# A change to a kernel

A Trainium2 kernel in raw Bass. Each change is traced through the code before it is run; then its result is given, and at the end why.

## The inputs

The reference program's inputs, by name, type and shape:

~~~text
x: float32 [16, 100, 512]
ctx_1024: float32 [16, 361, 256]
L0_xattn_Wq: float32 [512, 2048]
L0_xattn_Wk: float32 [256, 2048]
L0_xattn_Wv: float32 [256, 2048]
L0_xattn_Wo: float32 [2048, 512]
L0_xattn_gq: float32 [128]
L0_xattn_gk: float32 [128]
L0_ffn_w_gate: float32 [2048, 512]
L0_ffn_w_up: float32 [2048, 512]
L0_ffn_w_down: float32 [512, 2048]
~~~

## The kernel

This version passes the check below. Parts that the changes do not touch are left out, as marked.

~~~python
import concourse.bass as bass
from concourse import mybir
from contextlib import ExitStack
F32 = mybir.dt.float32
F32R = mybir.dt.float32r
BF16 = mybir.dt.bfloat16
FP8 = mybir.dt.float8e4
ALU = mybir.AluOpType
ACT = mybir.ActivationFunctionType
AX = mybir.AxisListType
P = 128
B, SQ, DIM = 16, 100, 512
SK, CD = 361, 256
H, D = 16, 128
INNER = H * D
FF = 2048
# ... lines 17 to 19 left out
SKP = SK + 1
DC, CC, FC = DIM // P, CD // P, FF // P
HG = 4
NG = H // HG
KW = [121, 120, 120]
KO = [0, 121, 241]
QS = 4
GB = 4
GT = GB * SQ
# ... lines 29 to 34 left out
TT = P
TILES = -(-T // TT)
LAST_TOK = T - TT
def build(nc, x, ctxT, ctx_k, wq, wk, wv, wo, gq, gk, w_ff, ident_in, had_in, out):
# ... lines 39 to 42 left out
    with ExitStack() as top:
        def sbt(ctx, name, shape, dt=F32):
            return ctx.enter_context(nc.sbuf_tensor(name, shape, dt))
        def sem(name):
            return top.enter_context(nc.semaphore(name))
# ... lines 48 to 51 left out
        ident = sbt(top, "ident", [P, P])
# ... lines 53 to 57 left out
        with ExitStack() as ctx:
            weights = {
                "wk_hi": sbt(ctx, "wk_hi", [P, CC, INNER], F32R),
                "wk_lo": sbt(ctx, "wk_lo", [P, CC, INNER], F32R),
                "wv": sbt(ctx, "wv_sb", [P, CC, INNER]),
# ... lines 63 to 68 stand in the diff
            attention(nc, sbt, sem, passed, weights, ident, rq_all, neg_half, asums, w127, d_q, d_o, d_first, ctxT, ctx_k, w_ff,
                      q_dram, rk_dram, o_dram, o_in, wt_dram)
        feed_forward(nc, sbt, sem, passed, ident, neg_half, w127, o_in, d_o, d_first, x, wo, had_in, o_dram, wt_dram, out)
def wait(eng, sem, count):
    if not (isinstance(count, int) and count <= 0):
        eng.wait_ge(sem, count)
def held(eng, value):
    return value if isinstance(value, int) else eng.snap(value)
def apart(eng, passed):
    eng.sem_inc(passed, 1)
def query_factors(nc, rq_all, neg_half, g, part):
    rows = rq_all[:, bass.ds(g * GB, GB), 2 * part:2 * part + 2]
    return nc.gpsimd.tensor_tensor(rows, rows, neg_half[0:SQ, :].unsqueeze(2).to_broadcast([SQ, GB, 2]), op=ALU.pow)
# ... lines 82 to 87 stand in the diff
        sb = lambda name, shape, dt=F32: sbt(ctx, name, shape, dt)
        s = sem
        wq_hi, wq_lo = sb("wq_hi", [P, DC, INNER], F32R), sb("wq_lo", [P, DC, INNER], F32R)
        stage = sb("stage", [P, 2, DC * QW])
        x_in = sb("x_in", [SQ, GB, DIM])
        xn = sb("xn", [SQ, GB, DIM])
        st, mv = sb("st", [SQ, GB, 6]), sb("mv", [SQ, GB, 2])
        ve, rstd = sb("ve", [SQ, GB]), sb("rstd", [SQ, GB])
        xT_hi, xT_lo = sb("xT_hi", [P, DC, GT], F32R), sb("xT_lo", [P, DC, GT], F32R)
# ... lines 97 to 100 left out
        q_out = sb("q_out", [P, QS, GT])
        sq = sb("sq1", [P, 2, GT])
# ... lines 103 to 119 stand in the diff
        for j in range(4):
            cols = slice(j * QW, (j + 1) * QW)
            pieces.append((wq.rearrange("(c p) n -> p c n", p=P)[:, :, cols], wq_hi[:, :, cols], wq_lo[:, :, cols]))
# ... lines 123 to 128 stand in the diff
        SPLIT_AT = {0: 1, 2: 2, 4: 3, 8: 4, 10: 5}
        sp_passed, pe_passed, dve_passed = (passed[e] for e in ("sp", "pe", "dve"))
        LOAD_AT = {0: 0, 3: 1, 7: 2, 10: 3}
        SUM_AT = {3: 0, 4: 1, 6: 2, 7: 3, 10: 4, 11: 5, 13: 6, 14: 7}
        block = ctx.enter_context(nc.Block())
        @block.sync
        def _(sp):
# ... lines 136 to 138 left out
            sp.dma_start(ident[:], ident_in).then_inc(d_id, 16)
            sp.dma_start(gqk[:], gq.rearrange("(p a) -> p a", a=1)).then_inc(d_g, 16)
            sp.dma_start(gk_sb[:], gk.rearrange("(p a) -> p a", a=1)).then_inc(d_g, 16)
            def load_piece(i):
                wait(sp, used[i % 2], i // 2)
                sp.dma_start(staged(i), pieces[i][0]).then_inc(d_st[i % 2], 16)
            def load_ff(g, c):
                src = w_ff[bass.ds(held(sp, g - 1), 1), c].rearrange("a p n -> p (a n)")
                wait(sp, used[c % 2], held(sp, g * 2 + (1 + c // 2)))
                apart(sp, sp_passed)
                sp.dma_start(stage[:, c % 2, :], src).then_inc(d_st[c % 2], 16)
            for i in range(4):
                load_piece(i)
            def group(g, last):
# ... lines 153 to 158 left out
                for h in range(H):
# ... lines 160 to 162 left out
                    if isinstance(g, int) and g == 0:
                        if h in (1, 3):
                            load_piece(4 + h // 2)
                        if h == H - 1:
                            sp.dma_start(wv_sb[:], wv.rearrange("(c p) n -> p c n", p=P)).then_inc(d_wv, 16)
                    elif h in LOAD_AT:
                        load_ff(g, LOAD_AT[h])
            group(0, False)
            with sp.Fori(1, G - 1) as g:
# ... lines 172 to 187 stand in the diff
                                        op=ALU.pow).then_inc(g_rstd, 1)
            def low_squares(g, h):
                wait(pool, v_sqhi, g * H + h + 1)
                nc.gpsimd.tensor_tensor(sq_lo[:, h % 2, :], sq[:, h % 2, :], sq_hi[:, h % 2, :].bitcast(F32),
                                        op=ALU.subtract).then_inc(g_sqlo, 1)
            def rms(g, part):
# ... lines 194 to 200 stand in the diff
                    if 6 <= h < 14 and not first:
                        rms(g - 1, h - 6)
# ... lines 203 to 207 left out
        @block.tensor
        def _(pe):
# ... lines 210 to 220 stand in the diff
                if h == 0:
                    wait(pe, v_ms, g)
                for part in (sq_hi, sq_lo):
                    last = nc.tensor.matmul(psS[:, 0:GT], sel[:, P - 1 - h:2 * P - 1 - h], part[:, h % 2, :],
                                            start=(h == 0 and part is sq_hi), stop=(h == H - 1 and part is sq_lo))
                last.then_inc(p_ss, 1)
            def factors(g):
                wait(pe, v_ms, g + 1)
                wait(pe, v_rq, g)
                apart(pe, pe_passed)
                for b in range(GB):
                    last = nc.tensor.transpose(psR[0:SQ, b, :], ms[:, b * SQ:(b + 1) * SQ], ident[0:H, 0:H])
# ... lines 233 to 249 stand in the diff
                    elif not first:
                        squares(g - 1, H - 2 + h)
                    if h == 4 and not first:
# ... lines 253 to 264 left out
        def _(act):
            act.wait_ge(g_const, 1)
            nc.scalar.activation(warm[:], neg_half[:], ACT.Copy)
            act.wait_ge(v_gain, 1)
# ... lines 269 to 274 stand in the diff
                    wait(act, d_st[c % 2], g * 32 + (c // 2 * 16 + 32))
                if i == 0:
                    wait(act, v_asum, g)
                half = stage[:, c % 2, k * FF // 2:(k + 1) * FF // 2]
                total = nc.scalar.activation(half, half, ACT.Abs, accum_out=asum[:, i:i + 1])
# ... lines 280 to 290 stand in the diff
                        high_xT(g + 1)
                    if first and h in SPLIT_AT:
                        split(SPLIT_AT[h])
                    if not first and h in SUM_AT:
                        sum_ff(g, SUM_AT[h])
                    wait(act, p_q, g * H + h + 1)
                    wait(act, d_q[h % QS], g * (H // QS * 16) + h // QS * 16)
# ... lines 298 to 315 stand in the diff
                nc.vector.tensor_reduce(asums[:, bass.ds(g - 1, 1)], asum[:], axis=AX.X, op=ALU.add).then_inc(v_asum, 1)
            def statistics(g, batches):
# ... lines 318 to 320 left out
                for b in batches:
                    wait(dve, v_stat, g * GB + b + 1)
                    apart(dve, dve_passed)
                    nc.vector.bn_aggr(mv[:, b, :], st[:, b, :]).then_inc(v_agg, 1)
                if GB - 1 in batches:
                    wait(dve, v_agg, (g + 1) * GB)
                    nc.vector.tensor_scalar(ve[:], mv[:, :, 1], EPS, None, ALU.add).then_inc(v_ve, 1)
            def norm(g, batches):
                wait(dve, g_rstd, g + 1)
                for b in batches:
                    wait(dve, p_xT, (g - 1) * GB + b + 1)
                    nc.vector.tensor_scalar(xn[:, b, :], x_in[:, b, :], mv[:, b, 0:1], rstd[:, b:b + 1],
                                            ALU.subtract, ALU.mult).then_inc(v_xn, 1)
            def factors(g):
                wait(dve, p_rq, g + 1)
                nc.vector.tensor_copy(rq_all[:, bass.ds(g * GB, GB), :], psR[0:SQ, :, :]).then_inc(v_rq, 1)
            def mean_squares(g):
                wait(dve, p_ss, (g + 1) * H)
# ... lines 339 to 348 stand in the diff
                    if h == H - 1 and not last:
                        low_xT(g + 1)
                    if first and h in SPLIT_AT:
                        split(SPLIT_AT[h])
# ... lines 353 to 356 left out
                            norm(g + 1, range(2 * (h - 7), 2 * (h - 7) + 2))
# ... lines 358 to 363 stand in the diff
                        factors(g - 1)
                if not first and not last:
                    sum_pieces(g)
            nc.vector.memset(asums[:], 0.0).then_inc(v_asum, 1)
            statistics(0, range(GB))
# ... lines 369 to 380 stand in the diff
def attention(nc, sbt, sem, passed, weights, ident, rq_all, neg_half, asums, w127, d_stored, d_o, d_first, ctxT, ctx_k, w_ff,
              q_dram, rk_dram, o_dram, o_in, wt_dram):
    wk_hi, wk_lo, wv_sb, sel = (weights[k] for k in ("wk_hi", "wk_lo", "wv", "sel"))
    UQ = HG * SQ
    LEAD = 11
    HEADS, UNITS = B * H, B * NG
    CHUNKS = 3 * WC * FF // DIM
    with ExitStack() as ctx:
# ... lines 389 to 395 stand in the diff
        rq = sb("rq", [SQ, 2, HG])
        k_hi, k_lo = sb("k_hi", [P, NG, HG, SKP], F32R), sb("k_lo", [P, NG, HG, SKP], F32R)
        sq = sb("sq2", [P, 2, SKP])
        sq_hi, sq_lo = sb("sq2_hi", [P, 2, SKP], F32R), sb("sq2_lo", [P, 2, SKP], F32R)
        ms = sb("ms2", [HG, SK])
        ms_sp, rk_sp = sb("ms_sp", [HG * SKR, SK // SKR]), sb("rk_sp", [HG * SKR, SK // SKR])
        rk = sb("rk", [SQ, 2, HG, SK])
        sc = sb("sc", [SQ, 2, SK])
        mx, nb, rs, ri = (sb(n, [SQ, 2]) for n in ("mx", "nb", "rs", "ri"))
        ex, pr = sb("ex", [SQ, 2, SK]), sb("pr", [SQ, 2, SK])
# ... lines 406 to 412 stand in the diff
        w_in, below = sb("w_in", [P, 2, DIM]), sb("below", [P, DIM], BF16)
        w_out = sb("w_out", [P, 2, DIM], FP8)
        psK = [ctx.enter_context(nc.psum_tensor(f"psK{i}", [P, 512], F32)) for i in range(2)]
        psN = ctx.enter_context(nc.psum_tensor("psN", [P, 512], F32))
# ... lines 417 to 420 left out
        d_cT, d_cK, d_ms, d_rs = s("d2_cT"), s("d2_cK"), s("d2_ms"), s("d2_rs")
        d_q, d_rb = ([s(f"d2_{n}{i}") for i in range(2)] for n in ("q", "rb"))
        a_cT, v_cT, a_cK, v_cK, v_zero = s("a2_cT"), s("v2_cT"), s("a2_cK"), s("v2_cK"), s("v2_zero")
        a_q, v_q, v_rq = s("a2_q"), s("v2_q"), s("v2_rq")
        p_k, a_k, v_klo, v_sqhi, g_sqlo = s("p2_k"), s("a2_k"), s("v2_klo"), s("v2_sqhi"), s("g2_sqlo")
        p_ss, v_ms, g_rk, g_rq = s("p2_ss"), s("v2_ms"), s("g2_rk"), s("g2_rq")
# ... lines 427 to 433 stand in the diff
        def real(i, count):
            return not isinstance(i, int) or 0 <= i < count
        def pipeline(eng, unit):
# ... lines 437 to 444 left out
            batch(B - 2, 0)
            batch(B - 1, 1)
            for j in range(2):
# ... lines 448 to 453 stand in the diff
        @block.sync
        def _(sp):
# ... lines 456 to 458 left out
                sp.dma_start(q_in[:, j % 2, :].rearrange("p (h q) -> p h q", q=SQ), src).then_inc(d_q[j % 2], 16)
# ... lines 460 to 466 stand in the diff
                src = [ctx_k[bass.ds(b, 1), KO[i]:KO[i] + KW[i], :].rearrange("a k c -> k (a c)") for i in range(3)]
                wait(sp, v_cK, b)
                for i in range(3):
                    sp.dma_start(cK_in[0:KW[i], i, :], src[i]).then_inc(d_cK, 16)
            def spread_rk(u, slot):
# ... lines 472 to 474 left out
                used = held(sp, u * HG - HG)
# ... lines 476 to 480 left out
                wait(sp, v_max, used)
                sp.dma_start(rk[:, slot, :, :].rearrange("p h k -> p (h k)"),
                             rk_dram[slot:slot + 1, :].to_broadcast([SQ, HG * SK])).then_inc(d_rb[slot], 16)
# ... lines 484 to 518 left out
        def _(pool):
            def low_squares(m, h):
                wait(pool, v_sqhi, m + 1)
                nc.gpsimd.tensor_tensor(sq_lo[:, h % 2, :], sq[:, h % 2, :], sq_hi[:, h % 2, :].bitcast(F32),
                                        op=ALU.subtract).then_inc(g_sqlo, 1)
# ... lines 524 to 531 left out
            def unit(u, b, j, par):
                for h in range(HG):
# ... lines 534 to 537 left out
                        rms(u + 1, 1)
                    if h == 3 and real(u + 2, UNITS):
# ... lines 540 to 546 stand in the diff
            def keys(m, j, h, slot):
                wait(pe, v_klo, m - 1)
                n = 0
                for c in range(CC):
# ... lines 551 to 556 left out
            def squares(m, h, v_ms_count):
                wait(pe, g_sqlo, m + 1)
# ... lines 559 to 564 left out
            def scores(n, u, j, h):
# ... lines 566 to 570 left out
                for i, (w, x) in enumerate(((q_hi, k_hi), (q_hi, k_lo), (q_lo, k_hi))):
                    last = nc.tensor.matmul(psS[0:SQ, 0:SKP], w[:, j % 2, cols], x[:, j, h, :],
                                            start=(i == 0), stop=(i == 2))
                last.then_inc(p_s, 1)
# ... lines 575 to 580 stand in the diff
                last.then_inc(p_t, 1)
            def gather(u, j, slot, c):
# ... lines 583 to 603 left out
            def unit(u, b, j, par):
                for h in range(HG):
                    n = u * HG + h
                    m = n + LEAD
                    if real(n, HEADS):
                        scores(n, u, j, h)
# ... lines 610 to 616 stand in the diff
                        squares(m - 2, hs, u + (h + LEAD - 2) // HG)
                    if real(n - 2, HEADS):
                        transposes(n - 2, (h - 2) % HG)
                    if h < 2 and real(u - 2, UNITS):
                        values(u - 2, (j - 2) % NG, (2 * h, 2 * h + 1))
                    if h >= 2 and real(u - 1, UNITS):
# ... lines 623 to 631 stand in the diff
            def high_cT(b, slot):
                wait(act, d_cT, b * 16)
                wait(act, p_k, b * H - H)
                nc.scalar.activation(cT_hi[:, slot, :, 0:SK], cT_in[:], ACT.Copy).then_inc(a_cT, 1)
            def high_cK(b, slot):
                wait(act, d_cK, b * 48)
                wait(act, p_z, (b - 1) * NG * CC)
                for i in range(3):
                    nc.scalar.activation(cK_hi[0:KW[i], slot, i, :], cK_in[0:KW[i], i, :], ACT.Copy).then_inc(a_cK, 1)
            def high_q(u, count, j):
                wait(act, d_q[j % 2], count)
                wait(act, p_s, u * HG - HG)
                nc.scalar.activation(q_hi[:, j % 2, :], q_in[:, j % 2, :], ACT.Copy).then_inc(a_q, 1)
# ... lines 645 to 648 left out
            def square_k(m, h):
                wait(act, g_sqlo, m - 1)
                nc.scalar.activation(sq[:, h % 2, :], psK[h % 2][:, 0:SKP], ACT.Square).then_inc(a_k, 1)
# ... lines 652 to 661 left out
            def high_pT(n, u, j, h):
                wait(act, p_t, n + 1)
                if h == 0:
                    wait(act, p_z, (u - 1) * CC)
                nc.scalar.activation(pT_hi[0:KW[0], j % 2, :, h * SQ:(h + 1) * SQ],
                                     psP[0:KW[0], 0:3 * SQ].rearrange("p (i q) -> p i q", q=SQ),
                                     ACT.Copy).then_inc(a_pT, 1)
            def copy_z(u):
                wait(act, p_z, u * CC + 1)
                wait(act, p_v, u)
                nc.scalar.activation(z[:, 0, :], psZ[0][:, 0:UQ], ACT.Copy).then_inc(a_z, 1)
            def copy_o(u, count, j):
                wait(act, p_v, u + 1)
                wait(act, d_o[j % 2], count)
                nc.scalar.activation(o[:, j % 2, :], psV[:, 0:UQ], ACT.Copy).then_inc(a_o, 1)
# ... lines 677 to 683 left out
            def unit(u, b, j, par):
                if real(u - 8, CHUNKS):
                    load_w(u - 8, b - 2, j)
                for h in range(HG):
                    n = u * HG + h
                    m = n + LEAD
# ... lines 690 to 696 stand in the diff
                    if h == 1 and real(u + 1, UNITS):
                        high_q(u + 1, (b * 2 + (j + 1) // 2 + 1) * 16, (j + 1) % NG)
# ... lines 699 to 705 left out
                        exponential(n, j, h)
                    if real(m, HEADS):
# ... lines 708 to 719 stand in the diff
            dve.wait_ge(v_mean, 1)
            for w in range(3):
                for i, factor in enumerate((0.5, -0.5)):
                    nc.vector.tensor_scalar(bounds[:, w * WC:(w + 1) * WC, i], wsc[:, w:w + 1].to_broadcast([P, WC]), factor,
                                            None, ALU.mult).then_inc(v_bounds, 1)
            nc.vector.tensor_scalar(w127[:], wsc[:], 1.0 / 127.0, None, ALU.mult).then_inc(v_bounds, 1)
            def load_bound(piece):
                if isinstance(piece, int):
                    wait(dve, v_bounds, 7)
                nc.vector.tensor_copy(bound[:], bounds[:, bass.ds(piece, 1), :].rearrange("p a i -> p (a i)")
                                      ).then_inc(v_bound, 1)
            def round_w(k, piece, j):
                wait(dve, d_w[j % 2], piece * 32 + (j // 2 * 16 + 16))
                wait(dve, v_bound, piece + 1)
# ... lines 734 to 736 left out
                wait(dve, v_below, k + 1)
                apart(dve, dve_passed)
# ... lines 739 to 745 stand in the diff
                wait(dve, a_cK, b * 3 + 3)
                for i in range(3):
                    last = nc.vector.tensor_tensor(cK_lo[0:KW[i], slot, i, :], cK_in[0:KW[i], i, :],
                                                   cK_hi[0:KW[i], slot, i, :].bitcast(F32), ALU.subtract)
                last.then_inc(v_cK, 1)
            def low_q(u, b, j):
                wait(dve, a_q, u + 1)
                nc.vector.tensor_tensor(q_lo[:, j % 2, :], q_in[:, j % 2, :], q_hi[:, j % 2, :].bitcast(F32),
                                        ALU.subtract).then_inc(v_q, 1)
                nc.vector.tensor_copy(rq[:, j % 2, :], rq_all[:, bass.ds(b, 1), j * HG:(j + 1) * HG]
                                      .rearrange("p a h -> p (a h)")).then_inc(v_rq, 1)
            def low_k(m, j, h):
                wait(dve, a_k, m + 1)
                nc.vector.tensor_tensor(k_lo[:, j, h, :], psK[h % 2][:, 0:SKP], k_hi[:, j, h, :].bitcast(F32),
                                        ALU.subtract).then_inc(v_klo, 1)
            def high_squares(m, h):
                wait(dve, p_ss, m - 1)
                nc.vector.tensor_copy(sq_hi[:, h % 2, :], sq[:, h % 2, :]).then_inc(v_sqhi, 1)
                if early(m):
                    wait(dve, v_sqhi, m + 1)
                    nc.vector.tensor_tensor(sq_lo[:, h % 2, :], sq[:, h % 2, :], sq_hi[:, h % 2, :].bitcast(F32),
                                            ALU.subtract).then_inc(g_sqlo, 1)
            def mean_squares(u):
                wait(dve, p_ss, u * HG + HG)
                wait(dve, d_ms, u * 16)
                nc.vector.tensor_scalar(ms[:], psN[0:HG, 0:SK], 1.0 / D, EPS, ALU.mult, ALU.add).then_inc(v_ms, 1)
            def low_pT(n, j, h):
                wait(dve, a_pT, n + 1)
                nc.vector.tensor_tensor(pT_lo[0:KW[0], j % 2, :, h * SQ:(h + 1) * SQ],
                                        psP[0:KW[0], 0:3 * SQ].rearrange("p (i q) -> p i q", q=SQ),
                                        pT_hi[0:KW[0], j % 2, :, h * SQ:(h + 1) * SQ].bitcast(F32),
                                        ALU.subtract).then_inc(v_pT, 1)
# ... lines 778 to 797 left out
            def copy_z(u):
                wait(dve, p_z, u * CC + 2)
                wait(dve, p_v, u)
                nc.vector.tensor_copy(z[:, 1, :], psZ[1][:, 0:UQ]).then_inc(v_z, 1)
            def unit(u, b, j, par):
                for h in range(HG):
# ... lines 804 to 816 left out
                        low_k(m - 1, *ahead(j, h + LEAD - 1))
                    if real(n, HEADS):
# ... lines 819 to 825 stand in the diff
                    if h == 2 and real(u + 1, UNITS):
                        low_q(u + 1, b + (j + 1) // NG, (j + 1) % NG)
# ... lines 828 to 832 left out
def feed_forward(nc, sbt, sem, passed, ident, neg_half, w127, o_in, d_stored, d_first, x, wo, had_in, o_dram, wt_dram, out):
    HF = FF // 2
    with ExitStack() as ctx:
        sb = lambda name, shape, dt=F32: sbt(ctx, name, shape, dt)
# ... lines 837 to 842 left out
        x_in, xn, xr = (sb(n, [P, DIM]) for n in ("x_in3", "xn3", "xr"))
        x1 = sb("x1", [P, 3, DIM])
        st, mv, ve, rstd = sb("st3", [P, 6]), sb("mv3", [P, 2]), sb("ve3", [P, 1]), sb("rstd3", [P, 1])
        xT_hi, xT_lo = sb("xT3_hi", [P, DC, TT], F32R), sb("xT3_lo", [P, DC, TT], F32R)
        mx4 = sb("mx4", [P, NB])
        mx, am, rc, sq = (sb(n, [P, 2]) for n in ("mx3", "am3", "rc3", "sq3"))
# ... lines 849 to 863 left out
        d_st = [s(f"d3_st{i}") for i in range(6)]
# ... lines 865 to 867 left out
        p_out, p_xT, p_rx, p_q1T, p_gu, p_hT, p_rh, p_q2T, p_down = (
# ... lines 869 to 880 left out
        pool_passed, pe_passed, dve_passed = (passed[e] for e in ("pool", "pe", "dve"))
        block = ctx.enter_context(nc.Block())
        def real(t):
            return not isinstance(t, int) or 0 <= t < TILES
# ... lines 885 to 892 left out
        def _(sp):
            def load_o(t, tok):
                src = o_dram[:, :, bass.ds(tok, TT)].rearrange("h d t -> d h t")
                wait(sp, v_o, min(t + 1, 3) if isinstance(t, int) else 3)
# ... lines 897 to 905 left out
            def store(t, tok):
                dst = out[bass.ds(tok, TT), :]
                wait(sp, g_y, t + 1 if isinstance(t, int) else sp.snap(t + 1))
                sp.dma_start(dst, y[:]).then_inc(d_out, 16)
            for i in range(PIECES):
                if i >= 6:
                    sp.wait_ge(v_w, i - 5)
                sp.dma_start(slots[i % 6].rearrange("p (h n) -> p h n", h=2), wo_v[i]).then_inc(d_st[i % 6], 16)
# ... lines 914 to 918 left out
            for i in range(2):
                sp.wait_ge(d_stored[i], 16 * B * NG // 2)
# ... lines 921 to 935 left out
        def _(pool):
# ... lines 937 to 941 left out
            def low_o(t):
                wait(pool, a_o, t + 2)
                nc.gpsimd.tensor_tensor(o_lo[:], o_in[:], o_hi[:].bitcast(F32), op=ALU.subtract).then_inc(g_o, 1)
            def move_residuals(t):
                wait(pool, g_y, t + 1)
                wait(pool, v_x1, min(t + 3, TILES) if isinstance(t, int) else t + 3)
# ... lines 948 to 977 left out
        def _(pe):
            def out_proj(t, heads):
                if heads[0] == 0:
                    wait(pe, v_o, min(t + 2, 3) if isinstance(t, int) else 3)
# ... lines 982 to 992 left out
            def norm_T(t):
# ... lines 994 to 996 left out
                last.then_inc(p_xT, 1)
# ... lines 998 to 1105 left out
        def _(act):
            def high_o(t):
                wait(act, d_o, t * 16)
                wait(act, v_o, min(t + 1, 3) if isinstance(t, int) else 3)
                wait(act, p_out, t)
                nc.scalar.activation(o_hi[:], o_in[:], ACT.Copy).then_inc(a_o, 1)
            def high_hT(t, n):
# ... lines 1113 to 1115 left out
                nc.scalar.activation(hT_hi[:, n * DC:(n + 1) * DC, :].rearrange("p c t -> p (c t)"),
                                     psT[n % 2][:], ACT.Copy).then_inc(a_hT, 1)
            def high_xT(t):
                wait(act, p_xT, t + 1)
                wait(act, p_rx, t)
                nc.scalar.activation(xT_hi[:].rearrange("p c t -> p (c t)"), psA[:], ACT.Copy).then_inc(a_xT, 1)
            def round1(t):
                wait(act, v_scale[0], 5 * t + 4)
                wait(act, v_q[0], t)
                nc.scalar.activation(mag1[:], psF[:], ACT.Copy, bias=MAGIC, scale=sq[:, 0:1]).then_inc(a_mag[0], 1)
            def round2(t):
                wait(act, v_scale[1], 5 * t + 4)
                wait(act, v_q[1], 2 * t)
                for k in range(2):
                    nc.scalar.activation(mag2[:, k * HF:(k + 1) * HF],
                                         psB[:, k * NB // 2:(k + 1) * NB // 2, :].rearrange("p n j -> p (n j)"), ACT.Copy,
                                         bias=MAGIC, scale=sq[:, 1:2]).then_inc(a_mag[1], 1)
            def copy_q2T(t):
                for k in range(2):
# ... lines 1135 to 1137 left out
                    nc.scalar.activation(q2T[:, k * FC // 2:(k + 1) * FC // 2, :].rearrange("p c t -> p (c t)"),
                                         psTb[k][:, 0:FC // 2 * TT], ACT.Copy).then_inc(a_q2T, 1)
            def copy_q1T(t):
                wait(act, p_q1T, t + 1)
                wait(act, p_gu, t * NB)
                nc.scalar.activation(q1T[:].rearrange("p c t -> p (c t)"), psTb[1][:, 0:DIM], ACT.Copy).then_inc(a_q1T, 1)
            def scale_down(t):
# ... lines 1145 to 1147 left out
                nc.scalar.activation(y[:], psF[:], ACT.Copy, scale=ald[:]).then_inc(a_y, 1)
# ... lines 1149 to 1180 left out
            def high_wo(i):
                act.wait_ge(d_st[i % 6], 16 * (i // 6 + 1))
# ... lines 1183 to 1185 left out
            for k in range(2):
                half = slice(k * H // 2, (k + 1) * H // 2)
                nc.scalar.activation(o_hi[:, half, :], o_in[:, half, :], ACT.Copy).then_inc(a_o, 1)
# ... lines 1189 to 1192 left out
        def _(dve):
            nc.vector.tensor_copy(ident_b[:], ident[:]).then_inc(v_ident, 1)
            for k in range(2):
                half = slice(k * H // 2, (k + 1) * H // 2)
                dve.wait_ge(a_o, k + 1)
                nc.vector.tensor_tensor(o_lo[:, half, :], o_in[:, half, :], o_hi[:, half, :].bitcast(F32),
                                        ALU.subtract).then_inc(v_o, 1)
            for i in range(PIECES):
                dve.wait_ge(a_w, i + 1)
                heads = slice(2 * i, 2 * i + 2)
                nc.vector.tensor_tensor(wo_lo[:, heads, :].rearrange("p h n -> p (h n)"), slots[i % 6],
                                        wo_hi[:, heads, :].rearrange("p h n -> p (h n)").bitcast(F32),
                                        ALU.subtract).then_inc(v_w, 1)
# ... lines 1206 to 1208 left out
            def low_hT(t, n):
                wait(dve, a_hT, t * NB + n + 1)
                nc.vector.tensor_tensor(hT_lo[:, n * DC:(n + 1) * DC, :].rearrange("p c t -> p (c t)"), psT[n % 2][:],
                                        hT_hi[:, n * DC:(n + 1) * DC, :].rearrange("p c t -> p (c t)").bitcast(F32),
                                        ALU.subtract).then_inc(v_hT, 1)
# ... lines 1214 to 1227 left out
            def norm(t):
                wait(dve, g_rs, t + 1)
                wait(dve, v_xr, t * 2)
                nc.vector.tensor_scalar(xn[:], x1[:, 2, :], mv[:, 0:1], rstd[:], ALU.subtract, ALU.mult).then_inc(v_xn, 1)
            def rotate_halves(t):
                wait(dve, v_xn, t + 1)
                wait(dve, p_xT, t)
                for k, op in enumerate((ALU.add, ALU.subtract)):
                    nc.vector.tensor_tensor(xr[:, k * HB:(k + 1) * HB], xn[:, 0:HB], xn[:, HB:], op).then_inc(v_xr, 1)
            def low_xT(t):
                wait(dve, a_xT, t + 1)
                nc.vector.tensor_tensor(xT_lo[:].rearrange("p c t -> p (c t)"), psA[:],
                                        xT_hi[:].rearrange("p c t -> p (c t)").bitcast(F32), ALU.subtract).then_inc(v_xT, 1)
            def scales(i, t, peaks, n, factor, weight):
# ... lines 1242 to 1250 left out
                nc.vector.tensor_scalar(sq[:, c], rc[:, c], 127.0 * norm_n, None, ALU.mult).then_inc(v_scale[i], 1)
# ... lines 1252 to 1266 left out
            def to_int(q, mag, count):
                nc.vector.tensor_scalar(q, mag, MAGIC, 127.0, ALU.subtract, ALU.min).then_inc(count, 1)
# ... lines 1269 to 1338 left out
def kernel(x, ctx_1024, L0_xattn_Wq, L0_xattn_Wk, L0_xattn_Wv, L0_xattn_Wo, L0_xattn_gq, L0_xattn_gk,
# ... lines 1340 to 1344 left out
    ctx = np.asarray(ctx_1024)
# ... lines 1346 to 1363 left out
~~~

## The check

Each version is built for the chip and then run in the instruction-level simulator with its race detector on. The run must end, and the outputs must be finite and agree with the reference within bounds. A version can fail by a data race, a semaphore race, a deadlock, NaN or inf, wrong values, a read of memory that it has not written, or a refusal by the build. The simulator fills memory that was never written with NaN and refuses most reads of bytes that still belong to an earlier tile.

## Change 1, to the kernel above

~~~diff
--- before.py
+++ after.py
@@ -63,6 +63,9 @@
                 "sel": sbt(ctx, "sel", [P, 2 * P - 1], F32R),
                 "cT_in": sbt(ctx, "cT_in", [P, CC, SK]),
                 "cK_in": sbt(ctx, "cK_in", [P, 3, CD]),
+                "cT_hi": sbt(ctx, "cT_hi", [P, 2, CC, SKP], F32R),
+                "cT_lo": sbt(ctx, "cT_lo", [P, 2, CC, SKP], F32R),
+                "ones": sbt(ctx, "ones", [P, P]),
             }
             queries(nc, sbt, sem, passed, weights, ident, rq_all, neg_half, asums, d_q, x, wq, wk, wv, gq, gk, w_ff,
                     ctxT, ctx_k, ident_in, q_dram)
@@ -82,6 +85,7 @@
 def queries(nc, sbt, sem, passed, weights, ident, rq_all, neg_half, asums, d_q, x, wq, wk, wv, gq, gk, w_ff, ctxT,
             ctx_k, ident_in, q_dram):
     wk_hi, wk_lo, wv_sb, sel = (weights[k] for k in ("wk_hi", "wk_lo", "wv", "sel"))
+    cT_in, cT_hi, cT_lo = (weights[k] for k in ("cT_in", "cT_hi", "cT_lo"))
     QW = HG * D
     KWD = INNER // 2
     with ExitStack() as ctx:
@@ -103,17 +107,18 @@
         sq_hi, sq_lo = sb("sq1_hi", [P, 2, GT], F32R), sb("sq1_lo", [P, 2, GT], F32R)
         ms = sb("ms1", [H, GT])
         psQ = [ctx.enter_context(nc.psum_tensor(f"psQ{i}", [P, 512], F32)) for i in range(2)]
-        psX = [ctx.enter_context(nc.psum_tensor(f"psX{i}", [P, DC, SQ], F32)) for i in range(GB)]
+        psX = [ctx.enter_context(nc.psum_tensor(f"psX{c}", [P, 512], F32)) for c in range(DC)]
         psS = ctx.enter_context(nc.psum_tensor("psS1", [P, 512], F32))
         psR = ctx.enter_context(nc.psum_tensor("psR", [P, GB, H], F32))
         d_x = [s(f"d1_x{b}") for b in range(GB)]
-        d_g, d_id, d_wv, d_c = s("d1_g"), s("d1_id"), s("d1_wv"), s("d1_c")
+        d_g, d_id, d_wv, d_c, d_cK = s("d1_g"), s("d1_id"), s("d1_wv"), s("d1_c"), s("d1_cK")
+        a_c = s("a1_c")
         d_st = [s("d1_st0"), s("d1_st1")]
         g_const, g_rstd, g_rq = s("g1_const"), s("g1_rstd"), s("g1_rq")
         v_gain, v_stat, v_agg, v_ve, v_xn = s("v1_gain"), s("v1_stat"), s("v1_agg"), s("v1_ve"), s("v1_xn")
-        a_whi, v_asum = s("a1_whi"), s("v1_asum")
+        a_first, v_first, a_whi, v_asum = s("a1_first"), s("v1_first"), s("a1_whi"), s("v1_asum")
         used = [s("used1_0"), s("used1_1")]
-        p_xT, a_xhi, v_xlo = s("p1_xT"), s("a1_xhi"), s("v1_xlo")
+        p_xT, p_read, a_xhi, v_xlo = s("p1_xT"), s("p1_read"), s("a1_xhi"), s("v1_xlo")
         p_q, a_q, v_sqhi, g_sqlo = s("p1_q"), s("a1_q"), s("v1_sqhi"), s("g1_sqlo")
         p_ss, v_ms, p_rq, v_rq = s("p1_ss"), s("v1_ms"), s("p1_rq"), s("v1_rq")
         pieces = []
@@ -123,6 +128,7 @@
         for j in range(2):
             cols = slice(j * KWD, (j + 1) * KWD)
             pieces.append((wk.rearrange("(c p) n -> p c n", p=P)[:, :, cols], wk_hi[:, :, cols], wk_lo[:, :, cols]))
+        halves = [slice(k * QW // 2, (k + 1) * QW // 2) for k in range(2)]
         def staged(i):
             c = pieces[i][1].shape[1]
             return stage[:, i % 2, :].rearrange("p (c n) -> p c n", c=c)
@@ -172,16 +178,20 @@
                 group(g, False)
             sp.dma_start(weights["cT_in"][:], ctxT[0].rearrange("(c p) k -> p c k", p=P)).then_inc(d_c, 16)
             for i in range(3):
-                sp.dma_start(weights["cK_in"][0:KW[i], i, :], ctx_k[0, KO[i]:KO[i] + KW[i], :]).then_inc(d_c, 16)
+                sp.dma_start(weights["cK_in"][0:KW[i], i, :], ctx_k[0, KO[i]:KO[i] + KW[i], :]).then_inc(d_cK, 16)
             group(G - 1, True)
             sp.wait_ge(d_wv, 16)
-            sp.wait_ge(d_c, 64)
+            sp.wait_ge(d_c, 16)
+            sp.wait_ge(d_cK, 48)
         @block.gpsimd
         def _(pool):
             nc.gpsimd.memset(neg_half[:], -0.5).then_inc(g_const, 1)
             nc.gpsimd.memset(sel[:].bitcast(F32), 0.0).then_inc(g_const, 1)
             pool.wait_ge(g_const, 2)
             nc.gpsimd.memset(sel[:, P - 1:P].bitcast(F32), 1.0).then_inc(g_const, 1)
+            nc.gpsimd.memset(weights["ones"][:], 1.0)
+            for part in (cT_hi, cT_lo):
+                nc.gpsimd.memset(part[:, :, :, SK:SKP].bitcast(F32), 0.0)
             def norm(g):
                 wait(pool, v_ve, g + 1)
                 nc.gpsimd.tensor_tensor(rstd[:], ve[:], neg_half[0:SQ, :].to_broadcast([SQ, GB]),
@@ -194,7 +204,7 @@
                 wait(pool, v_rq, g + 1)
                 query_factors(nc, rq_all, neg_half, g, part).then_inc(g_rq, 1)
             def group(g, first, last):
-                for h in range(H):
+                for h in range(H - 2 if last else H):
                     low_squares(g, h)
                     if h == 5 and not last:
                         norm(g + 1)
@@ -210,11 +220,11 @@
             pe.wait_ge(d_id, 16)
             pe.wait_ge(g_const, 3)
             def transposes(g):
+                wait(pe, v_xlo, g * DC)
                 for b in range(GB):
                     wait(pe, v_xn, g * GB + b + 1)
-                    wait(pe, v_xlo, (g - 1) * GB + b + 1)
                     for c in range(DC):
-                        last = nc.tensor.transpose(psX[b][:, c, :], xn[:, b, c * P:(c + 1) * P], ident[0:SQ, 0:SQ])
+                        last = nc.tensor.transpose(psX[c][:, b * SQ:(b + 1) * SQ], xn[:, b, c * P:(c + 1) * P], ident[0:SQ, 0:SQ])
                     last.then_inc(p_xT, 1)
             def squares(g, h):
                 wait(pe, g_sqlo, g * H + h + 1)
@@ -233,17 +243,24 @@
                 last.then_inc(p_rq, 1)
             def group(g, first, last_group):
                 for h in range(H):
-                    if first and h % HG == 0:
+                    if first and h == 0:
+                        pe.wait_ge(v_first, 1)
+                    elif first and h % HG == 0:
                         pe.wait_ge(used[h // HG % 2], h // HG // 2 + 1)
-                    if h == 0:
-                        wait(pe, v_xlo, (g + 1) * GB)
+                    if first and h == 2:
+                        pe.wait_ge(used[0], 1)
                     wait(pe, a_q, g * H + h - 1)
                     n = 0
                     for c in range(DC):
+                        if h == 0:
+                            wait(pe, v_xlo, g * DC + c + 1)
+                            apart(pe, pe_passed)
                         for w, m in ((wq_hi, xT_hi), (wq_hi, xT_lo), (wq_lo, xT_hi)):
                             last = nc.tensor.matmul(psQ[h % 2][:, 0:GT], w[:, c, h * D:(h + 1) * D], m[:, c, :],
                                                     start=(n == 0), stop=(n == 3 * DC - 1))
                             n += 1
+                        if h == H - 1 and c < DC - 1:
+                            last.then_inc(p_read, 1)
                     last.then_inc(p_q, 1)
                     if h >= 2:
                         squares(g, h - 2)
@@ -269,6 +286,9 @@
             def split(i):
                 act.wait_ge(d_st[i % 2], 16 * (i // 2 + 1))
                 nc.scalar.activation(pieces[i][1], staged(i), ACT.Copy).then_inc(a_whi, 1)
+            def split_first(k):
+                act.wait_ge(d_st[0], 16)
+                nc.scalar.activation(pieces[0][1][:, :, halves[k]], staged(0)[:, :, halves[k]], ACT.Copy).then_inc((a_first, a_whi)[k], 1)
             def sum_ff(g, i):
                 c, k = i // 2, i % 2
                 if k == 0:
@@ -280,11 +300,13 @@
                 if k == 1:
                     total.then_inc(used[c % 2], 1)
             def high_xT(g):
-                for b in range(GB):
-                    wait(act, p_xT, g * GB + b + 1)
-                    if b == 0:
+                wait(act, p_xT, g * GB + GB)
+                for c in range(DC):
+                    if c < DC - 1:
+                        wait(act, p_read, (g - 1) * (DC - 1) + c + 1)
+                    else:
                         wait(act, p_q, g * H)
-                    nc.scalar.activation(xT_hi[:, :, b * SQ:(b + 1) * SQ], psX[b][:], ACT.Copy).then_inc(a_xhi, 1)
+                    nc.scalar.activation(xT_hi[:, c, :], psX[c][:, 0:GT], ACT.Copy).then_inc(a_xhi, 1)
             def group(g, first, last):
                 for h in range(H):
                     if h == H - 1 and not last:
@@ -298,18 +320,25 @@
                     nc.scalar.activation(q_out[:, h % QS, :], psQ[h % 2][:, 0:GT], ACT.Copy, scale=gprod[:])
                     wait(act, g_sqlo, g * H + h - 1)
                     nc.scalar.activation(sq[:, h % 2, :], psQ[h % 2][:, 0:GT], ACT.Square).then_inc(a_q, 1)
-            split(0)
+            split_first(0)
             high_xT(0)
+            split_first(1)
             group(0, True, False)
             with act.Fori(1, G - 1) as g:
                 group(g, False, False)
             group(G - 1, False, True)
+            act.wait_ge(d_c, 16)
+            nc.scalar.activation(cT_hi[:, 0, :, 0:SK], cT_in[:], ACT.Copy).then_inc(a_c, 1)
         @block.vector
         def _(dve):
             def split(i):
                 dve.wait_ge(a_whi, i + 1)
                 nc.vector.tensor_tensor(pieces[i][2], staged(i), pieces[i][1].bitcast(F32),
                                         ALU.subtract).then_inc(used[i % 2], 1)
+            def split_first(k):
+                dve.wait_ge((a_first, a_whi)[k], 1)
+                nc.vector.tensor_tensor(pieces[0][2][:, :, halves[k]], staged(0)[:, :, halves[k]],
+                                              pieces[0][1][:, :, halves[k]].bitcast(F32), ALU.subtract).then_inc((v_first, used[0])[k], 1)
             def sum_pieces(g):
                 for i in range(2):
                     wait(dve, used[i], g * 2 + 3)
@@ -339,10 +368,10 @@
                 wait(dve, p_rq, g)
                 nc.vector.tensor_scalar(ms[:], psS[0:H, 0:GT], D * EPS, None, ALU.add).then_inc(v_ms, 1)
             def low_xT(g):
-                for b in range(GB):
-                    wait(dve, a_xhi, g * GB + b + 1)
-                    nc.vector.tensor_tensor(xT_lo[:, :, b * SQ:(b + 1) * SQ], psX[b][:],
-                                            xT_hi[:, :, b * SQ:(b + 1) * SQ].bitcast(F32),
+                for c in range(DC):
+                    wait(dve, a_xhi, g * DC + c + 1)
+                    nc.vector.tensor_tensor(xT_lo[:, c, :], psX[c][:, 0:GT],
+                                            xT_hi[:, c, :].bitcast(F32),
                                             ALU.subtract).then_inc(v_xlo, 1)
             def group(g, first, last):
                 for h in range(H):
@@ -358,6 +387,11 @@
                     wait(dve, a_q, g * H + h + 1)
                     wait(dve, p_ss, g * H + h - 1)
                     nc.vector.tensor_copy(sq_hi[:, h % 2, :], sq[:, h % 2, :]).then_inc(v_sqhi, 1)
+                    if last and h >= H - 2:
+                        wait(dve, v_sqhi, g * H + h + 1)
+                        wait(dve, g_sqlo, g * H + H - 2)
+                        nc.vector.tensor_tensor(sq_lo[:, h % 2, :], sq[:, h % 2, :], sq_hi[:, h % 2, :].bitcast(F32),
+                                                ALU.subtract).then_inc(g_sqlo, 1)
                     if h == 1 and not first:
                         mean_squares(g - 1)
                     if h == 5 and not first:
@@ -369,12 +403,15 @@
             dve.wait_ge(d_g, 32)
             nc.vector.tensor_tensor(gprod[:], gqk[:], gk_sb[:], ALU.mult).then_inc(v_gain, 1)
             norm(0, range(GB))
-            split(0)
+            split_first(0)
             low_xT(0)
+            split_first(1)
             group(0, True, False)
             with dve.Fori(1, G - 1) as g:
                 group(g, False, False)
             group(G - 1, False, True)
+            dve.wait_ge(a_c, 1)
+            nc.vector.tensor_tensor(cT_lo[:, 0, :, 0:SK], cT_in[:], cT_hi[:, 0, :, 0:SK].bitcast(F32), ALU.subtract)
             mean_squares(G - 1)
             sum_pieces(G - 1)
             factors(G - 1)
@@ -389,7 +426,7 @@
         sb = lambda name, shape, dt=F32: sbt(ctx, name, shape, dt)
         s = sem
         cT_in, cK_in = weights["cT_in"], weights["cK_in"]
-        cT_hi, cT_lo = sb("cT_hi", [P, 2, CC, SKP], F32R), sb("cT_lo", [P, 2, CC, SKP], F32R)
+        cT_hi, cT_lo, ones = (weights[k] for k in ("cT_hi", "cT_lo", "ones"))
         cK_hi, cK_lo = sb("cK_hi", [P, 2, 3, CD], F32R), sb("cK_lo", [P, 2, 3, CD], F32R)
         q_in = sb("q_in", [P, 2, UQ])
         q_hi, q_lo = sb("q_hi", [P, 2, UQ], F32R), sb("q_lo", [P, 2, UQ], F32R)
@@ -406,7 +443,6 @@
         pT_hi, pT_lo = sb("pT_hi", [P, 2, 3, UQ], F32R), sb("pT_lo", [P, 2, 3, UQ], F32R)
         z = sb("z", [P, CC, UQ])
         o = sb("o", [P, 2, UQ])
-        ones = sb("ones", [P, P])
         wsc = sb("wsc", [P, 3])
         bounds = sb("bounds", [P, 3 * WC, 2])
         bound = sb("bound", [P, 2])
@@ -427,7 +463,7 @@
         p_s, v_max, v_nb, a_ex, v_ri, a_pr = s("p2_s"), s("v2_max"), s("v2_nb"), s("a2_ex"), s("v2_ri"), s("a2_pr")
         p_t, a_pT, v_pT = s("p2_t"), s("a2_pT"), s("v2_pT")
         p_z, a_z, v_z, p_v, a_o = s("p2_z"), s("a2_z"), s("v2_z"), s("p2_v"), s("a2_o")
-        g_ones, p_sum, v_mean, v_bounds, v_bound = (s(n) for n in ("g2_ones", "p2_sum", "v2_mean", "v2_bounds", "v2_bound"))
+        p_sum, v_mean, v_bounds, v_bound = (s(n) for n in ("p2_sum", "v2_mean", "v2_bounds", "v2_bound"))
         v_below, v_wt = s("v2_below"), s("v2_wt")
         d_w, d_wt = ([s(f"d2_{n}{i}") for i in range(2)] for n in ("w", "wt"))
         sp_passed, act_passed, dve_passed = (passed[e] for e in ("sp", "act", "dve"))
@@ -448,6 +484,8 @@
                 unit(UNITS + j, B, j, 0)
         def early(m):
             return isinstance(m, int) and m < LEAD - 1
+        def first_batch(b):
+            return isinstance(b, int) and b == 0
         def ahead(j, h):
             return divmod((j * HG + h) % H, HG)
         block = ctx.enter_context(nc.Block())
@@ -460,7 +498,7 @@
             def load_cT(b):
                 b = held(sp, b)
                 src = ctxT[bass.ds(b, 1)].rearrange("a (c p) k -> p (a c) k", p=P)
-                wait(sp, v_cT, b)
+                wait(sp, v_cT, b - 1)
                 sp.dma_start(cT_in[:], src).then_inc(d_cT, 16)
             def load_cK(b):
                 b = held(sp, b)
@@ -540,7 +578,6 @@
                         rms(u + 2, 0)
                     if h == 1 and isinstance(u, int) and 0 <= u < H // 2:
                         query_factors(nc, rq_all, neg_half, G - 1, u).then_inc(g_rq, 1)
-            nc.gpsimd.memset(ones[:], 1.0).then_inc(g_ones, 1)
             pipeline(pool, unit)
         @block.tensor
         def _(pe):
@@ -575,6 +612,8 @@
             def transposes(n, h):
                 wait(pe, a_pr, n + 1)
                 wait(pe, v_pT, n)
+                if isinstance(n, int) and n == 0:
+                    pe.wait_ge(v_zero, 1)
                 for i in range(3):
                     last = nc.tensor.transpose(psP[0:KW[i], i * SQ:(i + 1) * SQ],
                                                pr[:, h % 2, KO[i]:KO[i] + KW[i]], ident[0:SQ, 0:SQ])
@@ -610,7 +649,7 @@
                     if real(m, HEADS):
                         jm, hm = ahead(j, h + LEAD)
                         if jm == 0 and hm == 0:
-                            wait(pe, v_cT, b + 2)
+                            wait(pe, v_cT, b + 1)
                         keys(m, jm, hm, 1 - par if j * HG + h + LEAD >= H else par)
                     if real(m - 2, HEADS):
                         hs = (h + LEAD - 2) % HG
@@ -623,9 +662,7 @@
                         if j == 1 and h == 2:
                             wait(pe, v_cK, b + 1)
                         gather(u - 1, (j - 1) % NG, par if j else 1 - par, h - 2)
-            pe.wait_ge(g_ones, 1)
             nc.tensor.matmul(psV[:, 0:3], ones[:], asums[:], start=True, stop=True).then_inc(p_sum, 1)
-            pe.wait_ge(v_zero, 3)
             pipeline(pe, unit)
         @block.scalar
         def _(act):
@@ -690,7 +727,7 @@
                     jm, hm = ahead(j, h + LEAD)
                     if real(n - 1, HEADS):
                         normalise(n - 1, (h - 1) % HG)
-                    if j == 0 and h == 1 and real(b + 1, B):
+                    if j == 0 and h == 1 and real(b + 1, B) and not first_batch(b + 1):
                         high_cT(b + 1, 1 - par)
                     if j == 2 and h == 0 and real(b + 1, B):
                         high_cK(b + 1, 1 - par)
@@ -708,12 +745,9 @@
                         square_k(m, hm)
                     if real(n - 2, HEADS):
                         high_pT(n - 2, u + (h - 2) // HG, (j + (h - 2) // HG) % NG, (h - 2) % HG)
-            act.wait_ge(v_zero, 3)
             pipeline(act, unit)
         @block.vector
         def _(dve):
-            nc.vector.memset(cT_hi[:, :, :, SK:SKP].bitcast(F32), 0.0).then_inc(v_zero, 1)
-            nc.vector.memset(cT_lo[:, :, :, SK:SKP].bitcast(F32), 0.0).then_inc(v_zero, 1)
             nc.vector.memset(psP[:], 0.0).then_inc(v_zero, 1)
             dve.wait_ge(p_sum, 1)
             nc.vector.tensor_scalar(wsc[:], psV[:, 0:3], 1.0 / (DIM * FF), EPS, ALU.mult, ALU.max).then_inc(v_mean, 1)
@@ -739,7 +773,7 @@
                 nc.vector.scalar_tensor_tensor(w_out[:, j % 2, :], w_in[:, j % 2, :], bound[:, 0:1], below[:], ALU.is_gt,
                                                ALU.subtract, saturate=False).then_inc(v_wt, 1)
             def low_cT(b, slot):
-                wait(dve, a_cT, b + 1)
+                wait(dve, a_cT, b)
                 nc.vector.tensor_tensor(cT_lo[:, slot, :, 0:SK], cT_in[:], cT_hi[:, slot, :, 0:SK].bitcast(F32),
                                         ALU.subtract).then_inc(v_cT, 1)
             def low_cK(b, slot):
@@ -819,7 +853,7 @@
                         negate_max(n, j, h)
                     if real(m - 1, HEADS):
                         high_squares(m - 1, (h + LEAD - 1) % HG)
-                    if j == 0 and h == 2 and real(b + 1, B):
+                    if j == 0 and h == 2 and real(b + 1, B) and not first_batch(b + 1):
                         low_cT(b + 1, 1 - par)
                     if j == 2 and h == 1 and real(b + 1, B):
                         low_cK(b + 1, 1 - par)
~~~

### Trace

1. The diff, hunk by hunk.
 - Outer weights: cT_hi, cT_lo and ones are allocated before both phases.
 - queries PSUM: psX is indexed by chunk c, one [P,512] bank each.
 - Semaphores: d_cK, a_c, a_first, v_first and p_read are added.
 - SP: the d_c/d_cK split. Pool: memsets of ones and the pads; its last group stops at h=13.
 - PE: per-chunk v_xlo waits, p_read, v_first, and a used[0] wait at h=2.
 - ACT/DVE: split_first halves, per-chunk high_xT/low_xT, batch-0 cT split at the tail, DVE low squares for h=14 and 15.
 - attention: v_cT and a_cT counts shift by one, v_zero drops from 3 increments to 1, g_ones goes.

2. Space in queries. cT_hi and cT_lo take 2·2·362·4 = 5792 B each and ones 512, so 12096 B more.
 - Large printed items: wk_hi, wk_lo, wv 49152; wq 65536; stage 16384; x_in and xn 16384; xT 12800; q_out 6400; the sq set 9600; cT_in and cK_in 5960; ms 1600; sel and ident about 1532.
 - That is about 185350, or 197450 with the growth. The usable space is about 208 KiB. About 15 KB remains for the outer tensors and lines 97-100, whose shapes are not printed; an o_in of 16·128·4 = 8192 B still fits.
 - PSUM: psX 4, psQ 2, psS 1, psR 1 bank at most, which is eight.

3. psX. Transposes of all four b write disjoint 100-column ranges of bank c. Could PE write a bank that ACT or DVE is reading?
 - `wait(act, p_xT, g * GB + GB)` holds ACT until all 16 transposes are done. DVE waits `a_xhi, g * DC + c + 1`, so it reads bank c after ACT has left it.
 - PE's next transposes wait `v_xlo, g * DC`, the DVE reads of the previous group, each behind ACT's read.
 - A later start flag in the bank clears bits and not data, as the Trainium skill's PSUM page says; nothing accumulates here. No conflict.

4. xT reuse. Group g-1 head 15 increments p_read after c=0,1,2, so (g-1)·3+c+1 is exactly the count awaited.
 - g=0 gives -2, -1, 0: skipped. g=1 gives 1, 2, 3. The last group, G-1, gives 3(G-2)+1 to 3(G-2)+3.
 - Chunk 3 waits p_q g·16. The increment sits on the third matmul of the chunk, and the TensorE page says matmuls complete in program order, so the xT_lo read is finished too.
 - DVE writes xT_lo[c] after a_xhi. PE at h=0 waits v_xlo g·4+c+1 before chunk c. Closed.

5. Can head 15 deadlock? ACT at h=15 waits for PE's head 15. PE's head 15 needs a_q g·16+14, given after ACT's h=13. PE's earlier squares(12) needs g_sqlo +13, from pool or DVE after h=12.
 - DVE in low_xT waits only on ACT. There is no cycle. Where transposes(g+1) sits in PE's loop is not printed; its inputs come from norm at DVE's h=7 and 8.

6. Piece 0. halves are columns 0:256 and 256:512, heads 0-1 and 2-3. PE waits v_first 1 at h=0 and used[0] 1 at h=2, before head 2's matmuls. At h=4 it takes used[1] 1, at h=8 used[0] 2.
 - ACT runs half 0, high_xT(0), half 1; DVE runs half 0, low_xT(0), half 1. Each DVE half waits on a_first or a_whi.
 - high_xT(0) needs only transposes(0), which need v_xn; DVE issues norm(0) before split_first(0). No cycle.
 - SP refills slot 0 after used[0] 1, on DVE's second half. The VectorE and ScalarE queues are strict FIFO, and half 1 follows half 0 on both. a_whi is 1 after piece 0, so split(1) still waits for 2.

7. Last group's low squares. Pool stops after h=13, leaving g_sqlo at g·16+14. Its rms calls lie in 6≤h<14, so none is lost; lines 203-207 are not printed.
 - DVE at h=14 waits v_sqhi for its own sq_hi, then g_sqlo +14, then makes +15; h=15 makes +16. Might pool and DVE increments both satisfy one wait? All of pool's precede DVE's through that wait, so each count has one maker.
 - sq_lo reuse: DVE first waits p_ss g·16+h-1, so squares(h-2) is done. ACT at h=15 waits +14 before rewriting sq[1]. Sound.

8. Batch-0 cT. SP loads cT_in with d_c alone, so ACT's wait of 16 has one DMA behind it; that removes the partial-count hazard of one semaphore over four DMAs. cK_in has d_cK, waited at 48.
 - ACT writes cT_hi slot 0 columns 0:361, then a_c; DVE writes cT_lo. Pool zeroed column 361 of both slots early, and g_sqlo waits order that before ACT.
 - ACT's last group needs v_asum G-1, made before DVE's tail. DVE waiting for a_c therefore makes no cycle.
 - cT_lo carries no increment. attention's PE reads it in the next Block. asums, last written in DVE's tail and read by attention's first matmul with no printed data wait, rests on the same Block boundary; so does wv_sb, which only SP awaits. ones is older still: PE's g_sqlo waits follow the pool memset.

9. attention counts. low_cT(b) now starts at b=1, giving v_cT = b and a_cT = b.
 - load_cT(1) waits 0: cT_in's batch-0 readers ended in the earlier Block. load_cT(2) waits v_cT 1. high_cT(1) waits d_cT 16, p_k 0, and writes slot 1. high_cT(2) waits p_k 16, freeing slot 0.
 - PE before batch b+1 waits v_cT b+1: 0 at b=-1, 1 at b=0, 15 at b=14. Matched, with no off-by-one.
 - Does the skip fire on all three engines? `first_batch(b + 1)` stands on ACT and DVE, and needs an integer b=-1. The prologue lines are not printed, but `real` tests integers for 0 ≤ i, and the final batches are called with fixed par 0 and 1 for B-2 and B-1, consistent with slot 0 for even batches.

10. v_zero. Only `memset(psP)` increments it now. PE waits 1 in `transposes` at n == 0, before its first psP write. query_factors treats u up to 7 as an integer, so n=0 is static and the wait is emitted.
 - ACT and DVE read psP only after p_t, behind PE's wait. ACT's removed wait is covered that way.
 - PE's opening matmul uses psV, a different tensor. DVE reads psV after p_sum, as before. Net semaphores rise by four; the full total is not printable.

11. Operands. The new pool instructions write SBUF only. DVE's new subtracts have inputs starting at partition 0. All are legal.

12. No fault was found. The riskiest access is PE reading cT_lo slot 0 across the Block boundary, with no semaphore of its own; the wv_sb and asums handoffs close it the same way. Next is the early overwrite of xT chunks, closed by `wait(act, p_read, (g - 1) * (DC - 1) + c + 1)`. The forecast is a pass; the residual doubt lies in unprinted lines and the space total.

Verdict before the run: it passes the check (chance of passing: 85 in 100).

### Result

The version passed the check.

## Why change 1 passed

A near version failed with a data race:

~~~text
PsumBankConflict: PSUM bank conflict (core 0): DVE READ(psX) and the earlier Activation READ(psX) both use PSUM bank 2, partitions 0-31, and nothing orders them: the earlier instruction is Activation instruction #6 and engine DVE is only synchronized with Activation instructions through #3.
Prior Instruction I-1562 : ACT Activation out=[dt.float32r@xT_hi_set+1200:[[1600, 128], [1, 400]]] in=[dt.float32@psX_set+300:[[2048, 128], [512, 4], [1, 100]], 0, 1, 0] func=ActivationFunctionType.Copy  update:S[a1_xhi]++1
[cut]
~~~

From that version to this one:

~~~diff
--- before.py
+++ after.py
@@ -108,6 +108,5 @@
         ms = sb("ms1", [H, GT])
         psQ = [ctx.enter_context(nc.psum_tensor(f"psQ{i}", [P, 512], F32)) for i in range(2)]
-        psX = ctx.enter_context(nc.psum_tensor("psX", [P, GB, 512], F32))
-        psXc = [psX[:, :, c * SQ:(c + 1) * SQ] for c in range(DC)]
+        psX = [ctx.enter_context(nc.psum_tensor(f"psX{c}", [P, 512], F32)) for c in range(DC)]
         psS = ctx.enter_context(nc.psum_tensor("psS1", [P, 512], F32))
         psR = ctx.enter_context(nc.psum_tensor("psR", [P, GB, H], F32))
@@ -226,5 +225,5 @@
                     wait(pe, v_xn, g * GB + b + 1)
                     for c in range(DC):
-                        last = nc.tensor.transpose(psX[:, b, c * SQ:(c + 1) * SQ], xn[:, b, c * P:(c + 1) * P], ident[0:SQ, 0:SQ])
+                        last = nc.tensor.transpose(psX[c][:, b * SQ:(b + 1) * SQ], xn[:, b, c * P:(c + 1) * P], ident[0:SQ, 0:SQ])
                     last.then_inc(p_xT, 1)
             def squares(g, h):
@@ -308,5 +307,5 @@
                     else:
                         wait(act, p_q, g * H)
-                    nc.scalar.activation(xT_hi[:, c, :].rearrange("p (b q) -> p b q", q=SQ), psXc[c], ACT.Copy).then_inc(a_xhi, 1)
+                    nc.scalar.activation(xT_hi[:, c, :], psX[c][:, 0:GT], ACT.Copy).then_inc(a_xhi, 1)
             def group(g, first, last):
                 for h in range(H):
@@ -372,6 +371,6 @@
                 for c in range(DC):
                     wait(dve, a_xhi, g * DC + c + 1)
-                    nc.vector.tensor_tensor(xT_lo[:, c, :].rearrange("p (b q) -> p b q", q=SQ), psXc[c],
-                                            xT_hi[:, c, :].rearrange("p (b q) -> p b q", q=SQ).bitcast(F32),
+                    nc.vector.tensor_tensor(xT_lo[:, c, :], psX[c][:, 0:GT],
+                                            xT_hi[:, c, :].bitcast(F32),
                                             ALU.subtract).then_inc(v_xlo, 1)
             def group(g, first, last):
~~~

The easiest place to break was psX, where ACT's `high_xT` and DVE's `low_xT` read the same PSUM data chunk by chunk, with ACT free to run up to three chunks ahead. DVE waits only `a_xhi, g * DC + c + 1`, so while it reads chunk c, ACT may be reading a later chunk. That is safe only if later chunks lie in other banks. Here `psX = [... nc.psum_tensor(f"psX{c}", [P, 512], F32)) for c in range(DC)]` gives each chunk its own 2 KiB bank.

The near version put batch b in bank b and chunk c at columns `c * SQ`, so every chunk read crossed all four banks. Its message names ACT I-1562, writing xT_hi+1200 (3·400) from psX+300 (3·100) over four banks 512 apart: chunk 3. DVE was synchronized only through Activation #3. If numbering starts at 1 with the `warm` copy, then `split_first(0)`, #3 is chunk 0 and #6 chunk 3. The DVE reader is likely `low_xT` chunk 0; its line is cut.

The deciding rule is in the Trainium skill's PSUM page and in the message: two engines may not access one bank and 32-partition quadrant together, two reads at different columns included. The page measured that as `PSUM_COLLISION` on trn2. Neither version is shown run on a chip (not run).

The trace in hindsight. The forecast was right. Step 3 decided it: one bank per chunk, with DVE reading bank c only after ACT has left it, and PE returning only after `v_xlo, g * DC`. It closed the risk that the near version shows, though step 12 ranked the cT_lo handoff and the xT chunks as riskier. No step that the forecast rests on proved false. Step 5's "from pool or DVE" is loose: g_sqlo +13 always comes from pool, because DVE makes only h=14 and 15 of the last group, as step 7 says.

Steps 8 and 12 rested on the Block boundary ordering cT_lo, asums and wv_sb, which no printed line states. Step 9 guessed the integer b=-1 prologue and step 10 the static n=0. Step 5's norm at h=7 and 8 leans on an omitted guard, and step 2's o_in shape is a guess. The pass settles these doubts for the simulator only.

To carry over. When a PSUM handoff between two engines is regrouped into chunks with one semaphore count per chunk, check that chunks which the two engines can access with nothing ordering them do not share a bank and 32-partition quadrant; unordered accesses to disjoint columns there still conflict, even when both engines only read.
